# A change to a kernel

A Trainium2 kernel in raw Bass. Each change is traced through the code before it is run; then its result is given, and at the end why.

## The inputs

The reference program's inputs, by name, type and shape:

~~~text
x: float32 [8, 128, 256]
ctx_512: float32 [8, 128, 64]
L0_attn_in_proj_w: float32 [1024, 256]
L0_attn_conv_w: float32 [512, 4]
L0_attn_x_proj_w: float32 [160, 512]
L0_attn_dt_proj_w: float32 [512, 128]
L0_attn_dt_proj_b: float32 [512]
L0_attn_A_log: float32 [512, 16]
L0_attn_D: float32 [512]
L0_attn_out_proj_w: float32 [256, 512]
L0_xattn_Wq: float32 [2048, 256]
L0_xattn_w_kc_q: float32 [16, 128, 192]
L0_xattn_w_kc_kv: float32 [16, 128, 64]
L0_xattn_W_qr: float32 [16, 192, 64]
L0_xattn_W_kr: float32 [16, 64, 64]
L0_xattn_Wo: float32 [256, 2048]
L0_ffn_w_up: float32 [512, 256]
L0_ffn_w_down: float32 [256, 512]
~~~

## The kernel

This version passes the check below. Parts that the changes do not touch are left out, as marked.

~~~python
from contextlib import ExitStack
import numpy as np
import concourse.bass as bass
from concourse import mybir
F32 = mybir.dt.float32
BF16 = mybir.dt.bfloat16
ALU = mybir.AluOpType
ACT = mybir.ActivationFunctionType
AX = mybir.AxisListType
P = 128
T = 8
DM = 256
DI = 512
NST = 16
CONV = 4
# ... lines 16 to 18 left out
HQ = DQ // 2
DC = 64
FF = 512
TOK = T * P
KM = DM // P
CI = DI // P
SA = 2
AG = NST // SA
NA = 4
RING = 4
WRING = 4
MRING = 2 * (DM + DQ)
# ... lines 31 to 37 left out
Q_EPS = 1e-5
QB = 127.0
ROUND = 1.5 * 2.0 ** 23
LOG1P_LEAD = 0.005126102144397369
LOG1P = ((-1.0091787944050354, 1.054368620450876), (0.085037870813565, 1.8093737199472424),
         (1.4305584042100898, 1.6479691307745081), (2.329466771417105, 0.6592544967069442))
def need(eng, sem, count):
    if isinstance(count, int) and count <= 0:
        return
# ... lines 47 to 53 stand in the diff
        def sem(name):
            return stack.enter_context(nc.semaphore(name))
        ps = stack.enter_context(nc.psum_tensor("ps", [P, 8, 512], F32))
        Mw = sb("Mw", [P, KM, 2, NH * HQ])
        Nw = sb("Nw", [P, G, 2, 4, P])
        Pw = sb("Pw", [P, NH // 2, DM])
# ... lines 60 to 66 stand in the diff
        w_out_s = sb("w_out_s", [P, CI, DM])
        reg_a = sb("reg_a", [P, 8192])
        reg_b = sb("reg_b", [P, 12288])
        reg_c = sb("reg_c", [P, 8192])
        hc = sb("hc", [P, WRING, DI])
        yT = sb("yT", [P, CI, P])
        x_t = sb("x_t", [P, DM])
        zs_t = sb("zs_t", [P, DI])
        ud_t = sb("ud_t", [P, DI])
# ... lines 76 to 78 left out
        convw_s = sb("convw_s", [P, CI, CONV])
        mring = sb("mring", [P, 2, MRING])
# ... lines 81 to 83 left out
        fsum, wsc, rws = small[:, 0:2], small[:, 2:4], small[:, 4:6]
# ... lines 85 to 96 left out
        shift = small[:, 58:62]
        mw_flat = Mw[:, :, :, :].rearrange("p k a n -> p (k a n)")
        nw_flat = Nw[:, :, :, :, :].rearrange("p g a c n -> p (g a c n)")
        pw_flat = Pw[:, :, :].rearrange("p a m -> p (a m)")
        wo_s = mw_flat[:, 0:4096].rearrange("p (h m) -> p h m", h=NH)
        kckv_s = mw_flat[:, 4096:5120]
        wqr_s = mw_flat[0:DC, 0:3072]
        wkr_s = mw_flat[0:DC, 3072:4096]
# ... lines 105 to 125 stand in the diff
        dA = reg_b[:, 8192:12288].rearrange("p (b n d) -> p b n d", b=RING, n=SA)
        delta_r = reg_c[:, 0:4096].rearrange("p (t d) -> p t d", t=T)
        du_r = reg_c[:, 4096:8192].rearrange("p (t d) -> p t d", t=T)
# ... lines 129 to 135 stand in the diff
            return reg_b[:, off[0] - n:off[0]]
        pc = carve(1536).rearrange("p (b a c n) -> p b a c n", b=2, a=2, c=QC)
        psn = carve(1536).rearrange("p (b a c n) -> p b a c n", b=2, a=2, c=QC)
# ... lines 139 to 150 left out
        hr = carve(512)
        hT = carve(512).rearrange("p (k n) -> p k n", k=FF // P)
        x3 = carve(256)
# ... lines 154 to 160 stand in the diff
        dve_free = sem("dve_free")
# ... lines 162 to 173 stand in the diff
        st_x = sem("st_x"); st_z = sem("st_z"); st_u = sem("st_u")
# ... lines 175 to 181 stand in the diff
        nrm = sem("nrm"); kvs_s = sem("kvs_s"); kts_s = sem("kts_s"); cte = sem("cte")
        st_x1 = sem("st_x1"); om = sem("om"); ln2 = sem("ln2"); rs2 = sem("rs2"); x2_s = sem("x2_s")
        t5m = sem("t5m"); t5e = sem("t5e"); t6m = sem("t6m"); q1c = sem("q1c"); q1_s = sem("q1_s")
        t7m = sem("t7m"); t7e = sem("t7e"); t8m = sem("t8m"); relu_s = sem("relu_s"); sq_s = sem("sq_s")
        t9m = sem("t9m"); t9e = sem("t9e"); t10m = sem("t10m"); q2c = sem("q2c"); q2_s = sem("q2_s")
        t11m = sem("t11m"); t11e = sem("t11e"); xr_s = sem("xr_s")
        t12m = sem("t12m"); ln3 = sem("ln3"); rs3 = sem("rs3")
        x3_s = sem("x3_s"); out_s = sem("out_s"); deq_s = sem("deq_s")
# ... lines 190 to 212 stand in the diff
            before[job] = held.get(slot_of[job]) if job[0] != "XB" and job != ("DTR", 1) else None
            held[slot_of[job]] = job
        def pair(job):
# ... lines 216 to 221 stand in the diff
        context_of = ps[:, 7, 256:512]
        block = stack.enter_context(nc.Block())
        @block.sync
# ... lines 225 to 243 stand in the diff
            for g in range(NST // NA):
# ... lines 245 to 250 stand in the diff
            def store_gates(p):
# ... lines 252 to 300 stand in the diff
                store_x1(t - 1)
                if t == 1:
                    sp.wait_ge(side_m, side_pos[("P", 3)] + 1)
                    sp.dma_start(wqr_s, w_qr).then_inc(ld["wqr"], 16)
                    sp.dma_start(wkr_s, w_kr).then_inc(ld["wqr"], 16)
                for m in range(2, NH // 2):
                    if side_pos[("M", 2 * m - 3)] // per_step == t - 1 and side_pos[("M", 2 * m - 3)] % per_step >= 2:
                        load_m(m)
            sp.wait_ge(arg_s, AG * (T - 1))
# ... lines 310 to 316 stand in the diff
                need(sp, ln2, 4 * t - 3)
                if isinstance(t, int) and t == 0:
                    sp.wait_ge(xa_s, 1)
                sp.dma_start(x1r, x1_dram[t]).then_inc(st_x1, 16)
# ... lines 321 to 330 left out
        def _(pe):
            def mm(o, l, r, start=True, stop=True):
                return pe.matmul(o, l, r, start=start, stop=stop)
            waited = set()
            def once(s, n):
                if (s.name, n) not in waited:
                    waited.add((s.name, n))
                    pe.wait_ge(s, n)
            for j, job in enumerate(jobs):
                kind, c = job
                if before[job]:
                    who, n = freed[before[job]]
                    pe.wait_ge(act_free if who == "act" else dve_free, n)
                o = pair(job)
                of = flat(job)
                if kind in ("XA", "XB"):
                    half = int(kind == "XB")
                    once(ld["xT2" if half else "xT"], 16)
                    once(ld["wx"], 16)
                    for k in range(KM):
                        last = mm(o[:, half, :], wx_s[:, k, c * P:(c + 1) * P],
                                  xT[:, k, half * 512:(half + 1) * 512], k == 0, k == KM - 1)
                elif kind == "Z":
                    once(ld["wz"], 16)
                    for half in range(2):
                        for k in range(KM):
                            last = mm(o[:, half, :], wz_s[:, k, c * P:(c + 1) * P],
# ... lines 358 to 363 stand in the diff
                                      U[:, k, j * 2 * P:(j + 1) * 2 * P], k == 0, k == CI - 1)
                elif kind == "BCT":
                    pe.wait_ge(dve_free, freed[("BC", 0)][1])
                    once(ld["consts"], 16)
                    for i in range(2):
                        last = pe.transpose(of[:, i * P:(i + 1) * P], bcT[:, i * P:(i + 1) * P], ident[:, :])
                elif kind == "DTR":
                    once(ld["xp"], 32)
                    for k in range(CI):
                        pe.wait_ge(silu_s, CI * c + k + 1)
# ... lines 374 to 392 stand in the diff
                        t = 2 * c + i
                        for k in range(CI):
                            last = pe.transpose(o[:, i, k * P:(k + 1) * P], U[:, k, t * P:(t + 1) * P], ident[:, :])
                last.then_inc(pe_job, 1)
            pe.wait_ge(dve_free, freed[("TU", T // 2 - 1)][1])
            def side_job(j):
                job = side[j]
                kind, c = job
# ... lines 401 to 429 left out
            Y = ps[:, 4, :]
            def turn_onto(o, src, start, stop):
                return pe.matmul(o, src, ident[:, :], start=start, stop=stop, is_transpose=True,
                                 skip_group_check=True)
# ... lines 434 to 441 stand in the diff
                for c in range(CI):
                    last = turn_onto(Y[:, c * P:(c + 1) * P], hc[:, slot, c * P:(c + 1) * P], False, last_state)
# ... lines 444 to 461 left out
            pe.wait_ge(ld["wout"], 16)
# ... lines 463 to 473 left out
            def project(t, g):
                k = G * t + g
                if g == 0:
                    pe.wait_ge(x1Te, t + 1)
# ... lines 478 to 516 left out
            def context(k, t, g):
# ... lines 518 to 522 left out
                for i in range(HG // 2):
                    for e in range(2):
                        last = mm(context_of[e * DC:(e + 1) * DC, i * P:(i + 1) * P], kv_step,
                                  probT[:, g % 2, 2 * i + e, :])
# ... lines 527 to 532 stand in the diff
                for i in range(NH // 2):
                    last = mm(ps[:, 7, 0:DM], ctxT[:, i, :], Pw[:, i, :], i == 0, i == NH // 2 - 1)
# ... lines 535 to 579 left out
            def slots(t, proj, merge, ff, lag=True, scan_end=False):
                for g in range(G):
                    k = G * t + g
                    places = [{0: 7, 2: 8}, {0: 9, 2: 10}, {2: 11, 4: 12}, {0: 5, 2: 6}][g]
                    def ffn_at(place):
                        if place in places and (merge if g == 3 else ff):
# ... lines 586 to 591 stand in the diff
                        turn_x1(T - 1)
                    if merge and g == 2:
# ... lines 594 to 611 left out
            pe.wait_ge(cst, 3)
            slots(0, True, False, False, lag=False, scan_end=True)
            pe.wait_ge(ld_had, 16)
# ... lines 615 to 635 left out
        def _(act):
            def take(job):
                act.wait_ge(pe_job, pos[job] + 1)
            act.wait_ge(ld["alog"], 16)
            act.activation(a_c, a_c, ACT.Exp).then_inc(ae_s, 1)
            act.wait_ge(cst, 1)
            act.activation(spare, neghalf, ACT.Silu).then_inc(act_passed, 1)
            act.wait_ge(ld["convw"], 16)
            def half_of(v, half):
                return v[:, half * 512:(half + 1) * 512]
            def last_tap(c, half):
                take(("XB" if half else "XA", c))
                act.activation(half_of(U[:, c, :], half), half_of(flat(("XA", c)), half), ACT.Copy,
                               scale=convw_s[:, c, CONV - 1:CONV]).then_inc(tap3, 1)
            def gated(c, half):
                if half:
                    act.wait_ge(dve_free, freed[("XB", c)][1])
# ... lines 653 to 655 left out
                act.activation(u, u, ACT.Silu).then_inc(silu_s, 1)
            def gates(p):
                take(("Z", p))
                if p >= 2:
                    act.wait_ge(z_out[p % 2], 16)
                act.activation(zs_st[:, p % 2, :], flat(("Z", p)), ACT.Silu).then_inc(act_free, 1)
            def low_rank(half):
                take(("DTR", half))
                act.activation(half_of(dtr, half), half_of(flat(("DTR", half)), half), ACT.Copy).then_inc(act_free, 1)
# ... lines 665 to 673 left out
            last_tap(1, 1)
            gated(0, 1)
# ... lines 676 to 712 stand in the diff
                act.wait_ge(h_s, NST * (t - 1) + n + 1)
                need(act, y_s, NST * (t - 1) + n + 2 - WRING)
# ... lines 715 to 729 stand in the diff
            act.wait_ge(cb_s, 2)
            act.wait_ge(dve_free, freed[("TU", 0)][1])
            act.activation(hc[:, 0, :], du_r[:, 0, :], ACT.Copy, scale=cb0).then_inc(hc_s, 1)
            def take_x1(t):
                act.wait_ge(x1Tm, t + 1)
                act.activation(x1T[:, :, bass.ts(t, P)],
                               ps[:, 6, DM:2 * DM].rearrange("p (k n) -> p k n", k=KM), ACT.Copy).then_inc(x1Te, 1)
# ... lines 737 to 741 left out
            def take_side(j):
                job = side[j]
                kind, c = job
# ... lines 745 to 752 stand in the diff
                    last = act.activation(pw_flat[:, c * 2 * DM:(c + 1) * 2 * DM], o, ACT.Copy)
                elif kind == "N":
                    if c == 0:
                        act.wait_ge(ld["zero"], 16)
# ... lines 757 to 785 left out
            def take_q(k, g):
                act.wait_ge(qmm, k + 1)
                need(act, smm, k - 1)
                act.activation(qk[:, g % 2].rearrange("p i n -> p (i n)"), ps[:, 2, 0:256], ACT.Copy).then_inc(qev, 1)
            def soft(k, g):
                act.wait_ge(mx, k + 1)
                need(act, ptm, k - 1)
                for h in range(HG):
                    last = act.activation(prob[:, g % 2, h, :], scores_of[:, h % 2, h // 2, :], ACT.Exp,
                                          bias=negm[:, g % 2, h:h + 1], accum_out=sums[:, g % 2, h:h + 1])
                last.then_inc(pexp, 1)
            def take_prob(k, g):
                act.wait_ge(ptm, k + 1)
                need(act, cxm, k - 1)
                act.activation(probT[:, g % 2].rearrange("p h n -> p (h n)"), ps[:, 5, :], ACT.Copy).then_inc(pte, 1)
# ... lines 801 to 806 left out
            tail = ps[:, 6, :]
            tail16 = tail.bitcast(BF16)
            def ffn(t, step):
# ... lines 810 to 812 left out
                elif step == 9:
                    act.wait_ge(t9m, t + 1)
                    act.activation(hT.rearrange("p k n -> p (k n)"), tail, ACT.Copy).then_inc(t9e, 1)
                elif step == 7:
                    act.wait_ge(t7m, t + 1)
                    act.activation(qT16[:, 0:KM, :].rearrange("p k n -> p (k n)"), tail16[:, 0:256],
                                   ACT.Copy).then_inc(t7e, 1)
                elif step == 8:
                    act.wait_ge(t8m, t + 1)
                    act.wait_ge(deq_s, 2 * t + 1)
                    act.activation(hr, tail, ACT.Relu, scale=deq).then_inc(relu_s, 1)
                    act.wait_ge(relu_s, t + 1)
                    act.activation(hr, hr, ACT.Square).then_inc(sq_s, 1)
                elif step == 11:
                    act.wait_ge(t11m, t + 1)
                    act.activation(qT16.rearrange("p k n -> p (k n)"), tail16[:, 0:512], ACT.Copy).then_inc(t11e, 1)
# ... lines 829 to 864 left out
            for step in (5, 7, 8, 9, 11):
                ffn(T - 1, step)
# ... lines 867 to 873 stand in the diff
            pool.tensor_copy(identb[:, :], ident[:, :]).then_inc(cst, 1)
            pool.wait_ge(ld["dsk"], 16)
            for c in range(CI):
                pool.tensor_scalar(diag_d[:, c, :], ident[:, :], dsk_s[:, c:c + 1], None, ALU.mult).then_inc(diagd_s, 1)
            pool.wait_ge(ld["ctx"], 32)
            hd = DC // 2
            cos = rkv_s[:, 0:1, :].to_broadcast([P, T, DC])
            pool.tensor_tensor(kv_rows[:, :, :], ctx_s, cos, ALU.mult).then_inc(kvp, 1)
            v = kvdup[:, :, 0:DC]
            pool.tensor_tensor(v[:, :, 0:hd], ctx_s[:, :, hd:DC],
                               rkv_s[:, 1:2, 0:hd].to_broadcast([P, T, hd]), ALU.mult).then_inc(kvp, 1)
            pool.tensor_tensor(v[:, :, hd:DC], ctx_s[:, :, 0:hd],
                               rkv_s[:, 1:2, hd:DC].to_broadcast([P, T, hd]), ALU.mult).then_inc(kvp, 1)
            pool.wait_ge(kvp, 3)
            pool.tensor_tensor(kv_rows[:, :, :], kv_rows[:, :, :], v, ALU.add).then_inc(kvp, 1)
# ... lines 889 to 891 left out
            def arg(t, g):
                if isinstance(t, int) and t == 1:
                    pool.wait_ge(ld[f"abc{g * SA // NA}"], 16)
                need(pool, da_s, NST * (t - 1) + SA * (g + 1 - RING))
                pool.sem_inc(pool_passed, 1)
                pool.tensor_tensor(dA[:, g % RING], delta_r[:, bass.ds(t, 1), :].to_broadcast([P, SA, DI]),
                                   Abc[:, g * SA:(g + 1) * SA, :], ALU.mult).then_inc(arg_s, 1)
# ... lines 899 to 907 stand in the diff
                rstd_of(veps, rstd, ln1, 3 * t, rs1)
            scan_step(1)
# ... lines 910 to 915 stand in the diff
                pool.tensor_tensor(rq[:, g % 2].rearrange("p a c n -> p (a c n)"),
                                   pc[:, g % 2].rearrange("p a c n -> p (a c n)"),
                                   psn[:, g % 2].rearrange("p a c n -> p (a c n)"), ALU.add).then_inc(radd, 1)
# ... lines 919 to 927 left out
            def step_kT(t):
# ... lines 929 to 932 left out
                pool.tensor_copy(kvT_step, kvT[:, bass.ds(t, 1), :].rearrange("p t n -> p (t n)")).then_inc(kts_s, 1)
# ... lines 934 to 954 left out
        def _(dve):
            def take(job):
                dve.wait_ge(pe_job, pos[job] + 1)
            n_conv = 0
            for half in range(2):
                for c in range(CI):
                    dve.wait_ge(tap3, CI * half + c + 1)
                    take(("XB" if half else "XA", c))
                    xin = flat(("XA", c))
                    for back in range(1, CONV):
                        lag = back * P
                        lo, hi = (512, TOK) if half else (lag, 512)
                        ins = dve.scalar_tensor_tensor(
                            U[:, c, lo:hi], xin[:, lo - lag:hi - lag], convw_s[:, c, CONV - 1 - back:CONV - back],
                            U[:, c, lo:hi], ALU.mult, ALU.add)
                        if back < CONV - 1:
                            n_conv += 1
                            ins.then_inc(conv_s, 1)
# ... lines 973 to 1027 stand in the diff
            dve.tensor_copy(bc[:, :, :].rearrange("p (j i) n -> p i j n", i=2),
# ... lines 1029 to 1046 stand in the diff
                return bc[:, bass.ds(t, 1), n:n + 1].rearrange("p t n -> p (t n)")
            def state_decay(t, n):
                dve.wait_ge(da_s, NST * (t - 1) + n + 1)
                E_n = ps[:, n % RING, :]
                if isinstance(t, int) and t == 1:
                    dve.scalar_tensor_tensor(E_n, E_n, step_b(0, n), step_du(0), ALU.mult,
                                             ALU.mult).then_inc(dah_s, 1)
                    return
                dve.tensor_tensor(E_n, E_n, H[:, n, :], ALU.mult).then_inc(dah_s, 1)
            def state_add(t, n):
# ... lines 1057 to 1059 left out
                dve.scalar_tensor_tensor(H[:, n, :], step_du(t), step_b(t, n), ps[:, n % RING, :], ALU.mult,
                                         ALU.add).then_inc(h_s, 1)
            def gate(t):
# ... lines 1063 to 1065 left out
                dve.tensor_tensor(yT[:, :, :].rearrange("p c n -> p (c n)"), ps[:, 4, :], zs_t[:, :],
                                  ALU.mult).then_inc(y2_s, 1)
            def center(chain, start, xin, st, ag, ve):
# ... lines 1069 to 1073 left out
                dve.tensor_scalar(ve, ag[:, 1:2], LN_EPS, None, ALU.add).then_inc(chain, 1)
# ... lines 1075 to 1077 left out
            def norm1(t):
# ... lines 1079 to 1081 left out
                dve.tensor_scalar(x1[:, :], ps[:, 6, 0:DM], aggr[:, 0:1], rstd, ALU.subtract,
                                  ALU.mult).then_inc(x1_s, 1)
# ... lines 1084 to 1115 left out
            tail = ps[:, 6, :]
            def norm2(t):
# ... lines 1118 to 1129 left out
                dve.tensor_tensor(xh[:, P:DM], x2_new[:, 0:P], x2_new[:, P:DM], ALU.subtract).then_inc(xh_s, 1)
            def quantize(t, n, src, m, inv, de, w, chain, done):
                root = float(np.sqrt(n))
                dve.tensor_reduce(m, src, AX.X, ALU.max, apply_absolute_value=True).then_inc(chain, 1)
                dve.wait_ge(chain, 5 * t + 1)
                dve.tensor_scalar(m, m, Q_EPS * root, 1.0 / QB, ALU.max, ALU.mult).then_inc(chain, 1)
                dve.wait_ge(chain, 5 * t + 2)
                dve.reciprocal(inv, m).then_inc(chain, 1)
                dve.tensor_scalar(de, m, 1.0 / root, w, ALU.mult, ALU.mult).then_inc(deq_s, 1)
                dve.wait_ge(chain, 5 * t + 3)
                dve.tensor_scalar(qf[:, 0:n], src, inv, -QB, ALU.mult, ALU.max).then_inc(chain, 1)
                dve.wait_ge(chain, 5 * t + 4)
                dve.tensor_scalar(qf[:, 0:n], qf[:, 0:n], QB, ROUND, ALU.min, ALU.add).then_inc(chain, 1)
                dve.wait_ge(chain, 5 * t + 5)
                dve.tensor_scalar(qb16[:, 0:n], qf[:, 0:n], -ROUND, None, ALU.add).then_inc(done, 1)
            def ffn(t, step, normed=None):
# ... lines 1146 to 1160 left out
                else:
# ... lines 1162 to 1165 left out
                    dve.scalar_tensor_tensor(xpre2, tail[:, 0:DM], deq2, x2, ALU.mult, ALU.add).then_inc(ln3, 1)
            def norm3(t):
# ... lines 1168 to 1171 left out
                dve.tensor_scalar(x3, xpre2, aggr2[:, 0:1], rstd2, ALU.subtract, ALU.mult).then_inc(x3_s, 1)
            def slots(t, proj, merge, ff, lag=True, scan_end=False, maximum_first=False):
                for g in range(G):
# ... lines 1175 to 1177 left out
                    if proj:
                        rope(k, g)
# ... lines 1180 to 1185 stand in the diff
                    if early:
                        row_max(k - 1, g - 1)
                    if merge and g == 3:
                        ffn(t - 1, 6)
                    if ff and g == 1:
# ... lines 1191 to 1193 left out
                    if ff and g == 0:
                        ffn(t - 2, 9)
                    if ff and g == 2:
                        ffn(t - 2, 12, t if merge else T)
                        norm3(t - 2)
# ... lines 1199 to 1206 stand in the diff
            slots(T - 1, True, True, True, maximum_first=True)
            last = G * T - 1
            normalize(last - 1, G - 2)
# ... lines 1210 to 1235 left out
def _constants():
# ... lines 1237 to 1239 left out
    rope_q = np.stack([np.stack([pick(cos[:, :HQ]), pick(cos[:, HQ:])], 1),
# ... lines 1241 to 1250 left out
def kernel(**inputs):
# ... lines 1252 to 1258 left out
    arrays = {
        "x_fm": _tiles(x.reshape(TOK, DM).T),
        "x_tiles": c(x.transpose(0, 2, 1).reshape(T, KM, P, P).transpose(0, 2, 1, 3)),
        "wx": _tiles(w_in[:DI].T),
        "wz": _tiles(w_in[DI:].T),
        "conv_w": _tiles(a["L0_attn_conv_w"]),
        "w_xp": _tiles(a["L0_attn_x_proj_w"].T),
# ... lines 1266 to 1277 left out
        "w_up": c(_tiles(a["L0_ffn_w_up"].T).reshape(P, -1)),
        "w_dn": c(_tiles(a["L0_ffn_w_down"].T).reshape(P, -1)),
        **_constants(),
    }
    nc = bacc.Bacc("TRN2", target_bir_lowering=False, num_devices=1)
# ... lines 1283 to 1289 stand in the diff
    return r.results[0]["out"]
~~~

## The check

Each version is built for the chip and then run in the instruction-level simulator with its race detector on. The run must end, and the outputs must be finite and agree with the reference within bounds. A version can fail by a data race, a semaphore race, a deadlock, NaN or inf, wrong values, a read of memory that it has not written, or a refusal by the build. The simulator fills memory that was never written with NaN and refuses most reads of bytes that still belong to an earlier tile. The race detector takes semaphore waits and drains, with what follows from them, as order. Queue order serves between TensorE's matmuls and transposes, except in the row-tile case below; on another engine it does not order a compute instruction's write after an earlier compute instruction's read, whatever the distance. It also counts as data races, when nothing orders them, two engines on one PSUM bank and 32-partition quadrant, reads included; two matmuls from different row tiles of one tiling mode into one bank and quadrant; and two Pool instructions in which different Q7 cores both read or both write the same 16 partitions, the cores being counted from each operand's start partition. A wait on an engine's compute instruction covers its earlier compute instructions. Most reads of SBUF or PSUM bytes last written under another tensor's name are refused, padding included.

## Change 1, to the kernel above

~~~diff
--- before.py
+++ after.py
@@ -47,7 +47,7 @@
     eng.wait_ge(sem, count)
 def decoder_layer(nc, x_fm, x_tiles, wx, wz, conv_w, w_xp, w_dt, b_dt, a_log, d_skip, w_out,
                   w_q, w_kcq, w_qr, w_kr, w_kckv, w_o, ctx_kv, w_up, w_dn,
-                  ident_c, rope_q, rope_kv, had, zeros, out, zs_dram, ud_dram, x1_dram, a_dram):
+                  ident_c, rope_q, rope_kv, had, zeros, out, zs_dram, u_dram, x1_dram, a_dram):
     with ExitStack() as stack:
         def sb(name, shape, dt=F32):
             return stack.enter_context(nc.sbuf_tensor(name, shape, dt))
@@ -60,7 +60,7 @@
         ident = sb("ident", [P, P])
         identb = sb("identb", [P, P], BF16)
         wupq = sb("wupq", [P, KM, FF], BF16)
-        wdnq = sb("wdnq", [P, FF // P, DM], BF16)
+        dsk_wdn = sb("dsk_wdn", [P, DI])
         kvT = sb("kvT", [P, T, P])
         kv_rows = sb("kv_rows", [P, T, DC])
         x1T = sb("x1T", [P, KM, TOK])
@@ -105,21 +105,20 @@
         kvdup = mw_flat[:, 5120:6144].rearrange("p (t n) -> p t n", t=T)
         U = reg_b[:, 0:4096].rearrange("p (c n) -> p c n", c=CI)
         E = reg_b[:, 4096:6144].rearrange("p (s n) -> p s n", s=2)
-        ud_st = reg_b[:, 8192:10240].rearrange("p (s n) -> p s n", s=2)
-        squares = [reg_b[:, o:o + 1024] for o in (6144, 7168, 10240, 11264)]
+        squares = [[reg_b[:, o:o + 1024] for o in pair] for pair in ((6144, 8192), (7168, 9216), (10240,), (11264,))]
         xT = nw_flat[:, 0:2048].rearrange("p (k n) -> p k n", k=KM)
         wx_s = nw_flat[:, 2048:3072].rearrange("p (k n) -> p k n", k=KM)
         wz_s = nw_flat[:, 3072:4096].rearrange("p (k n) -> p k n", k=KM)
         dtr = pw_flat[:, 0:1024]
         wxp_s = pw_flat[:, 1024:1664].rearrange("p (c n) -> p c n", c=CI)
         zs_st = x1T[:, :, :]
-        bdt_bc = mring[:, 0:1, 0:DI]
+        bdt_row = mring[0:1, 0, 0:DI]
         ones = x1[:, 0:P]
         a_c = x1[:, P:P + NST * DI // P]
         wdt_s = zs_t[:, :]
         bcT = x_t[:, :]
-        diag_d = ud_t[:, :].rearrange("p (c n) -> p c n", c=CI)
-        wup_raw, wdn_raw = kvT[:, :, :].rearrange("p t n -> p (t n)"), hc[:, 2:4, :].rearrange("p s d -> p (s d)")
+        diag_d = dsk_wdn[:, :].rearrange("p (c n) -> p c n", c=CI)
+        wdnq = dsk_wdn[:, :].bitcast(BF16).rearrange("p (k m) -> p k m", k=FF // P)
         ctx_s = yT[:, :, :].rearrange("p c n -> p (c n)").rearrange("p (t d) -> p t d", t=T)
         Abc = reg_a[:, 0:NST * DI].rearrange("p (n d) -> p n d", n=NST)
         H = reg_b[:, 0:NST * DI].rearrange("p (n d) -> p n d", n=NST)
@@ -129,7 +128,8 @@
         ropeq_s = reg_a[:, 0:1536].rearrange("p (w a c n) -> p w a c n", w=2, a=2, c=QC)
         had_s = reg_a[:, 1536:1536 + P]
         x2_new = reg_a[:, 1792:1792 + DM]
-        wdn_again = reg_a[:, 2048:3072]
+        wup_raw, wdn_raw = reg_a[:, 2048:3072], reg_a[:, 3072:4096]
+        ones_ff = reg_a[:, 4096:4096 + P]
         off = [0]
         def carve(n):
             off[0] += n
@@ -154,7 +154,7 @@
         xh = carve(256)
         qb16 = carve(256).bitcast(BF16)
         qT16 = carve(256).bitcast(BF16).rearrange("p (k n) -> p k n", k=FF // P)
-        names = ("xT xT2 wx wz convw dsk bdt alog xp wqr wo ffw ctx consts wout zero abc0 abc1 abc2 abc3 m0 m1").split()
+        names = ("xT xT2 wx wz convw dsk bdt alog xp wqr wo ctx consts wout zero abc0 abc1 abc2 abc3 m0 m1").split()
         ld = {n: sem("ld_" + n) for n in names}
         pe_job = sem("pe_job")
         act_free = sem("act_free")
@@ -162,12 +162,12 @@
         tap3 = sem("tap3"); conv_s = sem("conv_s"); conv_a = sem("conv_a"); silu_s = sem("silu_s")
         abs_s = sem("abs_s"); exp_s = sem("exp_s"); ae_s = sem("ae_s"); a_out = sem("a_out")
         soft_s = sem("soft_s"); sqr_s = sem("sqr_s")
-        delta_s = sem("delta_s"); diagd_s = sem("diagd_s")
-        z_out = [sem(f"z_out{i}") for i in range(2)]; ud_out = [sem(f"ud_out{i}") for i in range(2)]
+        diagd_s = sem("diagd_s")
+        z_out = [sem(f"z_out{i}") for i in range(2)]; u_out = sem("u_out")
         side_m = sem("side_m"); side_e = sem("side_e")
         kvp = sem("kvp"); kv_ready = sem("kv_ready")
         cst = sem("cst")
-        ffs = sem("ffs"); ffq = sem("ffq")
+        ffs = sem("ffs"); ffq = sem("ffq"); ffm = sem("ffm")
         dve_passed = sem("dve_passed"); pool_passed = sem("pool_passed"); act_passed = sem("act_passed")
         arg_s = sem("arg_s"); da_s = sem("da_s"); dah_s = sem("dah_s"); h_s = sem("h_s")
         cb_s = sem("cb_s"); hc_s = sem("hc_s"); y_s = sem("y_s"); udm = sem("udm")
@@ -175,7 +175,7 @@
         y2_s = sem("y2_s")
         op_s = sem("op_s"); ln1 = sem("ln1"); rs1 = sem("rs1"); x1_s = sem("x1_s")
         x1Tm = sem("x1Tm"); x1Te = sem("x1Te"); x1_out = sem("x1_out")
-        ld_rope = sem("ld_rope"); ld_had = sem("ld_had"); ld_wdn = sem("ld_wdn")
+        ld_rope = sem("ld_rope"); ld_had = sem("ld_had"); ld_ffw = sem("ld_ffw")
         xa_s = sem("xa_s"); ropem = sem("ropem"); radd = sem("radd"); qmm = sem("qmm")
         qev = sem("qev"); smm = sem("smm"); mx = sem("mx"); pexp = sem("pexp"); ptm = sem("ptm")
         pte = sem("pte"); cxm = sem("cxm"); rcp = sem("rcp")
@@ -190,23 +190,19 @@
         lev_s = sem("lev_s"); lev2_s = sem("lev2_s"); xh_s = sem("xh_s")
         def row(kind, *cs):
             return [(kind, c) for c in cs]
-        jobs = row("XA", *range(CI)) + row("XB", *range(CI)) + row("DTR", 0) + row("DT", 0, 1) + row("FF", 0)
-        jobs += row("DTR", 1) + row("DT", 2, 3) + row("BC", 0) + row("BCT", 0) + row("UD", 0, 1) + row("Z", 0, 1)
-        jobs += row("UD", 2, 3) + row("TU", 0, 1) + row("Z", 2, 3) + row("TU", 2, 3)
-        slot_of = dict(zip(jobs, (0, 1, 2, 3, 0, 1, 2, 3, 0, 1, 2, 3, 0, 1, 2, 3, 0, 1, 2, 3, 0, 1, 2, 1, 2, 3, 0, 1, 2)))
-        by_act = ("Z", "DTR", "UD")
+        jobs = row("XA", *range(CI)) + row("XB", *range(CI)) + row("DTR", 0) + row("DT", 0) + row("BC", 0)
+        jobs += row("BCT", 0) + row("DT", 1) + row("DTR", 1) + row("TU", 0) + row("DT", 2) + row("Z", 0)
+        jobs += row("DT", 3) + row("Z", 1) + row("TU", 2, 1) + row("Z", 2) + row("TU", 3) + row("Z", 3)
+        slot_of = dict(zip(jobs, (0, 1, 2, 3, 0, 1, 2, 3, 0, 1, 3, 3, 2, 0, 0, 1, 3, 2, 0, 1, 3, 0, 1, 3)))
+        taken_by_dve = row("XB", *range(CI)) + row("BC", 0) + row("BCT", 0) + row("DT", 0) + row("TU", 0)
+        taken_by_dve += row("DT", 1, 2) + row("TU", 2, 1) + row("DT", 3) + row("TU", 3)
+        taken_by_act = row("DTR", 0, 1) + row("Z", *range(CI))
         side = row("P", *range(4)) + row("KV", 0, 1) + row("N", *range(2 * QC)) + row("M", *range(NH))
         side_pos = {job: j for j, job in enumerate(side)}
         per_step = len(side) // (T - 1)
         pos = {job: j for j, job in enumerate(jobs)}
-        freed = {}
-        tally = {"act": 0, "dve": 0}
-        for kind, c in jobs:
-            if kind == "XA":
-                continue
-            who = "act" if kind in by_act else "dve"
-            tally[who] += 1
-            freed[(kind, c)] = (who, tally[who])
+        freed = {job: ("dve", j + 1) for j, job in enumerate(taken_by_dve)}
+        freed.update({job: ("act", j + 1) for j, job in enumerate(taken_by_act)})
         before = {}
         held = {}
         for job in jobs:
@@ -216,6 +212,8 @@
             return ps[:, 2 * slot_of[job]:2 * slot_of[job] + 2, :]
         def flat(job):
             return pair(job).rearrange("p a n -> p (a n)")
+        def square(i, p):
+            return squares[i][p % len(squares[i])]
         def side_bank(job):
             return ps[:, 5 + 2 * (side_pos[job] % 2), :]
         scores_of = ps[:, 3:5, 0:256].rearrange("p e (i n) -> p e i n", i=2)
@@ -225,19 +223,17 @@
         def _(sp):
             sp.dma_start(wx_s, wx).then_inc(ld["wx"], 16)
             sp.dma_start(xT[:, :, 0:512], x_fm[:, :, 0:512]).then_inc(ld["xT"], 16)
+            sp.dma_start(convw_s[:, :, :], conv_w).then_inc(ld["convw"], 16)
             sp.dma_start(a_c, a_log.rearrange("n d -> (n d)").rearrange("(p j) -> p j", p=P)).then_inc(ld["alog"], 16)
             sp.dma_start(xT[:, :, 512:TOK], x_fm[:, :, 512:TOK]).then_inc(ld["xT2"], 16)
-            sp.dma_start(convw_s[:, :, :], conv_w).then_inc(ld["convw"], 16)
-            sp.dma_start(wz_s, wz).then_inc(ld["wz"], 16)
+            sp.dma_start(wxp_s, w_xp).then_inc(ld["xp"], 16)
+            sp.dma_start(wdt_s, w_dt).then_inc(ld["xp"], 16)
+            sp.dma_start(bdt_row, b_dt).then_inc(ld["bdt"], 16)
             sp.dma_start(ident[:, :], ident_c).then_inc(ld["consts"], 16)
             sp.dma_start(dsk_s[:, :], d_skip).then_inc(ld["dsk"], 16)
-            sp.dma_start(wxp_s, w_xp).then_inc(ld["xp"], 16)
-            sp.dma_start(wdt_s, w_dt).then_inc(ld["xp"], 16)
-            sp.dma_start(wup_raw, w_up).then_inc(ld["ffw"], 16)
-            sp.dma_start(wdn_raw, w_dn).then_inc(ld["ffw"], 16)
+            sp.dma_start(wz_s, wz).then_inc(ld["wz"], 16)
             sp.wait_ge(ae_s, 1)
             sp.dma_start(a_dram.rearrange("n d -> (n d)").rearrange("(p j) -> p j", p=P), a_c).then_inc(a_out, 16)
-            sp.dma_start(bdt_bc, b_dt.partition_broadcast(P)).then_inc(ld["bdt"], 16)
             sp.dma_start(ctx_s, ctx_kv).then_inc(ld["ctx"], 16)
             sp.dma_start(rkv_s[:, :, :], rope_kv).then_inc(ld["ctx"], 16)
             sp.wait_ge(a_out, 16)
@@ -245,6 +241,12 @@
                 sp.dma_start(Abc[:, g * NA:(g + 1) * NA, :],
                              a_dram[g * NA:(g + 1) * NA].rearrange("n d -> (n d)").partition_broadcast(P)
                              ).then_inc(ld[f"abc{g}"], 16)
+            for half in range(2):
+                sp.wait_ge(silu_s, CI * (half + 1))
+                for c in range(CI):
+                    sp.dma_start(u_dram[half * (T // 2):(half + 1) * (T // 2), :, c * P:(c + 1) * P].rearrange("t d b -> d t b"),
+                                 U[:, c, half * 512:(half + 1) * 512].rearrange("p (t b) -> p t b", t=T // 2)
+                                 ).then_inc(u_out, 16)
             sp.dma_start(w_out_s[:, :, :], w_out).then_inc(ld["wout"], 16)
             sp.dma_start(wo_s, w_o).then_inc(ld["wo"], 16)
             sp.dma_start(kckv_s, w_kckv).then_inc(ld["wo"], 16)
@@ -252,49 +254,40 @@
                 sp.wait_ge(act_free, freed[("Z", p)][1])
                 sp.dma_start(zs_dram[:, :, p * P:(p + 1) * P].rearrange("t d b -> d t b"),
                              zs_st[:, p % 2, :].rearrange("p (t b) -> p t b", t=T)).then_inc(z_out[p % 2], 16)
-            def store_skip(p):
-                sp.wait_ge(act_free, freed[("UD", p)][1])
-                sp.dma_start(ud_dram[2 * p:2 * p + 2].rearrange("t b d -> b t d"),
-                             ud_st[:, p % 2, :].rearrange("p (t d) -> p t d", t=2)).then_inc(ud_out[p % 2], 16)
             def load_m(m):
                 s = m % 2
                 if m == 0:
-                    sp.wait_ge(dve_free, freed[("DT", T // 2 - 1)][1])
+                    sp.wait_ge(pe_job, pos[("DT", T // 2 - 1)] + 1)
                 if m >= 2:
                     sp.wait_ge(side_m, side_pos[("M", 2 * m - 3)] + 1)
                 sp.dma_start(mring[:, s, 0:2 * DM], w_q[:, 2 * m:2 * m + 2, :]).then_inc(ld[f"m{s}"], 16)
                 sp.dma_start(mring[:, s, 2 * DM:MRING], w_kcq[:, 2 * m:2 * m + 2, :]).then_inc(ld[f"m{s}"], 16)
-            store_skip(0)
-            store_skip(1)
-            store_gates(0)
-            store_gates(1)
-            store_skip(2)
-            store_skip(3)
-            load_m(0)
-            load_m(1)
-            for o in ud_out:
-                sp.wait_ge(o, 16 * (T // 4))
-            sp.wait_ge(pe_job, pos[("UD", T // 2 - 1)] + 1)
+            sp.wait_ge(u_out, 16 * 2 * CI)
             def stage(t):
-                need(sp, udm, t)
-                sp.dma_start(ud_t[:, :], ud_dram[t]).then_inc(st_u, 16)
+                if t > 0:
+                    need(sp, udm, t)
+                    sp.dma_start(ud_t[:, :], u_dram[t]).then_inc(st_u, 16)
                 need(sp, y2_s, t)
-                if t == 0:
-                    store_gates(2)
-                    store_gates(3)
-                    for o in z_out:
-                        sp.wait_ge(o, 16 * (CI // 2))
                 sp.dma_start(zs_t[:, :], zs_dram[t]).then_inc(st_z, 16)
                 need(sp, op_s, t)
                 sp.dma_start(x_t[:, :].rearrange("p (k n) -> p k n", k=KM), x_tiles[t]).then_inc(st_x, 16)
             def store_x1(t):
                 sp.wait_ge(x1_s, t + 1)
                 sp.dma_start(x1_dram[t], x1[:, :]).then_inc(x1_out, 16)
+            sp.dma_start(ud_t[:, :], u_dram[0]).then_inc(st_u, 16)
+            for p in range(CI):
+                store_gates(p)
+                if p == 1:
+                    load_m(0)
+                    load_m(1)
+            for o in z_out:
+                sp.wait_ge(o, 16 * (CI // 2))
             stage(0)
-            sp.wait_ge(pe_job, pos[("Z", CI - 1)] + 1)
-            sp.dma_start(nw_flat, zeros).then_inc(ld["zero"], 16)
             for t in range(1, T):
                 stage(t)
+                if t == 1:
+                    sp.wait_ge(pe_job, pos[("Z", CI - 1)] + 1)
+                    sp.dma_start(nw_flat, zeros).then_inc(ld["zero"], 16)
                 for m in range(2, NH // 2):
                     if side_pos[("M", 2 * m - 3)] // per_step == t - 1 and side_pos[("M", 2 * m - 3)] % per_step < 2:
                         load_m(m)
@@ -310,7 +303,8 @@
             sp.wait_ge(da_s, NST * (T - 1))
             sp.dma_start(reg_a[:, 0:1536], rope_q).then_inc(ld_rope, 16)
             sp.dma_start(had_s, had).then_inc(ld_had, 16)
-            sp.dma_start(wdn_again, w_dn).then_inc(ld_wdn, 16)
+            sp.dma_start(wup_raw, w_up).then_inc(ld_ffw, 16)
+            sp.dma_start(wdn_raw, w_dn).then_inc(ld_ffw, 16)
             store_x1(T - 1)
             sp.wait_ge(x1_out, 16 * T)
             def stage_x1(t):
@@ -358,6 +352,7 @@
                                       xT[:, k, half * 512:(half + 1) * 512], k == 0, k == KM - 1)
                 elif kind == "BC":
                     for k in range(CI):
+                        pe.wait_ge(silu_s, CI + k + 1)
                         for j in range(T // 2):
                             last = mm(of[j * 2 * NST:(j + 1) * 2 * NST, 0:2 * P],
                                       wxp_s[:, k, RANK:RANK + 2 * NST],
@@ -374,19 +369,12 @@
                         last = mm(o[:, c, :], wxp_s[:, k, 0:RANK], U[:, k, c * 512:(c + 1) * 512], k == 0, k == CI - 1)
                 elif kind == "DT":
                     once(act_free, freed[("DTR", c // 2)][1])
+                    once(ld["bdt"], 16)
+                    once(cst, 2)
                     for i in range(2):
                         t = 2 * c + i
-                        last = mm(o[:, i, :], dtr[:, t * P:(t + 1) * P], wdt_s)
-                elif kind == "FF":
-                    pe.wait_ge(ffs, 2)
-                    pe.wait_ge(cst, 2)
-                    last = mm(of[:, 0:2], ones[:, :], fsum)
-                elif kind == "UD":
-                    once(diagd_s, CI)
-                    for i in range(2):
-                        t = 2 * c + i
-                        for k in range(CI):
-                            last = mm(o[:, i, k * P:(k + 1) * P], U[:, k, t * P:(t + 1) * P], diag_d[:, k, :])
+                        mm(o[:, i, :], dtr[:, t * P:(t + 1) * P], wdt_s, True, False)
+                        last = mm(o[:, i, :], ones[0:1, :], bdt_row, False, True)
                 elif kind == "TU":
                     once(ld["consts"], 16)
                     for i in range(2):
@@ -434,8 +422,10 @@
             def skip_sum(t):
                 need(pe, y2_s, t)
                 pe.wait_ge(st_u, 16 * (t + 1))
+                once(diagd_s, CI)
                 for c in range(CI):
-                    last = turn_onto(Y[:, c * P:(c + 1) * P], ud_t[:, c * P:(c + 1) * P], c == 0, False)
+                    last = pe.matmul(Y[:, c * P:(c + 1) * P], diag_d[:, c, :], ud_t[:, c * P:(c + 1) * P],
+                                     start=c == 0, stop=False, skip_group_check=True)
                 last.then_inc(udm, 1)
             def state_sum(slot, count, last_state):
                 pe.wait_ge(hc_s, count)
@@ -527,6 +517,11 @@
                 last.then_inc(cxm, 1)
             tail = ps[:, 6, :]
             tail16 = tail.bitcast(BF16)
+            def weight_sums():
+                pe.wait_ge(ffs, 2)
+                pe.wait_ge(cst, 4)
+                pe.wait_ge(x1Te, T)
+                mm(tail[:, 0:2], ones_ff, fsum).then_inc(ffm, 1)
             def merge_heads(t):
                 pe.wait_ge(cte, G * t + G)
                 need(pe, ln2, 4 * t - 3)
@@ -586,6 +581,8 @@
                             ffn(t - 1 if g == 3 else t - 2, places[place])
                     if proj:
                         project(t, g)
+                    if merge and not ff and g == 0:
+                        weight_sums()
                     if scan_end and g == 0:
                         out_proj(T - 1)
                     if scan_end and g == 1:
@@ -676,37 +673,38 @@
             last_tap(2, 1)
             gated(1, 1)
             last_tap(3, 1)
+            low_rank(0)
             gated(2, 1)
             gated(3, 1)
-            low_rank(0)
             def step_pair(buf, p):
                 return buf[:, 2 * p:2 * p + 2, :].rearrange("p t d -> p (t d)")
+            def magnitude(p):
+                take(("DT", p))
+                need(act, soft_s, len(LOG1P) * (p - 2) + 1)
+                act.activation(E[:, p % 2, :], flat(("DT", p)), ACT.Abs).then_inc(abs_s, 1)
             def squares_of(p):
                 e = E[:, p % 2, :]
-                act.wait_ge(dve_free, freed[("DT", p)][1])
-                need(act, delta_s, p - 1)
-                act.activation(e, step_pair(delta_r, p), ACT.Abs).then_inc(abs_s, 1)
                 act.wait_ge(abs_s, p + 1)
                 act.activation(e, e, ACT.Exp, scale=-1.0).then_inc(exp_s, 1)
                 if p == 0:
                     low_rank(1)
                 act.wait_ge(exp_s, p + 1)
                 for i in range(len(LOG1P)):
-                    if p >= 1:
-                        act.wait_ge(soft_s, 5 * (p - 1) + (5 if i == 0 else i + 1))
-                    act.activation(squares[i], e, ACT.Square, bias=shift[:, i:i + 1]).then_inc(sqr_s, 1)
-            def skips(p):
-                take(("UD", p))
-                if p >= 2:
-                    act.wait_ge(ud_out[p % 2], 16)
-                act.activation(ud_st[:, p % 2, :], flat(("UD", p)), ACT.Copy).then_inc(act_free, 1)
+                    q = p - len(squares[i])
+                    if q >= 0:
+                        if i == 0:
+                            act.wait_ge(dve_free, freed[("DT", q)][1])
+                        else:
+                            act.wait_ge(soft_s, len(LOG1P) * q + i + 1)
+                    act.activation(square(i, p), e, ACT.Square, bias=shift[:, i:i + 1],
+                                   scale=LOG1P_LEAD ** 0.5 if i == 0 else 1.0).then_inc(sqr_s, 1)
             def decay(t, n):
                 act.wait_ge(arg_s, AG * (t - 1) + n // SA + 1)
                 need(act, h_s, NST * (t - 1) + n + 1 - RING)
                 if t == 1 and n == 0:
                     act.wait_ge(act_free, freed[("Z", CI - 1)][1])
                 if t == 1 and n == 2:
-                    act.wait_ge(dve_free, freed[("TU", T // 2 - 2)][1])
+                    act.wait_ge(dve_free, freed[("TU", T // 2 - 1)][1])
                 act.activation(ps[:, n % RING, :], dA[:, n // SA % RING, n % SA, :], ACT.Exp,
                                scale=-1.0).then_inc(da_s, 1)
             def weigh(t, n):
@@ -715,15 +713,15 @@
                 s = NST + n
                 act.activation(hc[:, (n + 1) % WRING, :], H[:, n, :], ACT.Copy,
                                scale=bc[:, t, s:s + 1]).then_inc(hc_s, 1)
+            magnitude(0)
             squares_of(0)
-            skips(0)
-            skips(1)
+            magnitude(1)
             squares_of(1)
+            magnitude(2)
+            squares_of(2)
+            magnitude(3)
             gates(0)
             gates(1)
-            skips(2)
-            skips(3)
-            squares_of(2)
             squares_of(3)
             gates(2)
             gates(3)
@@ -745,8 +743,6 @@
                 o = side_bank(job)
                 act.wait_ge(side_m, j + 1)
                 if kind == "KV":
-                    if c == 0:
-                        act.wait_ge(ffq, 1)
                     last = act.activation(kvT[:, c * (T // 2):(c + 1) * (T // 2), :].rearrange("p t n -> p (t n)"), o,
                                           ACT.Copy)
                 elif kind == "P":
@@ -867,7 +863,7 @@
         @block.gpsimd
         def _(pool):
             for i, (a, _) in enumerate(LOG1P):
-                pool.memset(shift[:, i:i + 1], -a)
+                pool.memset(shift[:, i:i + 1], -a * LOG1P_LEAD ** 0.5 if i == 0 else -a)
             pool.memset(neghalf, -0.5).then_inc(cst, 1)
             pool.memset(ones[:, :], 1.0).then_inc(cst, 1)
             pool.wait_ge(ld["consts"], 16)
@@ -899,9 +895,7 @@
             def rstd_of(v, r, s, n, o):
                 pool.wait_ge(s, n)
                 pool.tensor_tensor(r, v, neghalf, ALU.pow).then_inc(o, 1)
-            pool.wait_ge(delta_s, T // 2)
-            for o in ud_out:
-                pool.wait_ge(o, 16 * (T // 4))
+            pool.wait_ge(dve_free, freed[("DT", T // 2 - 1)][1])
             def scan_step(t):
                 for g in range(AG):
                     arg(t, g)
@@ -910,6 +904,8 @@
             with pool.Fori(2, T) as t:
                 scan_step(t)
             rstd_of(veps, rstd, ln1, 3 * T, rs1)
+            pool.wait_ge(arg_s, AG * (T - 1))
+            pool.memset(ones_ff, 1.0).then_inc(cst, 1)
             def rope_sum(k, g):
                 pool.wait_ge(ropem, k + 1)
                 need(pool, qmm, k - 1)
@@ -973,55 +969,42 @@
                             dve.wait_ge(conv_s, n_conv)
                         else:
                             ins.then_inc(dve_free if half else conv_a, 1)
-            dve.wait_ge(ld["ffw"], 32)
-            dve.tensor_reduce(fsum[:, 0:1], wup_raw, AX.X, ALU.add, apply_absolute_value=True).then_inc(ffs, 1)
-            dve.tensor_reduce(fsum[:, 1:2], wdn_raw, AX.X, ALU.add, apply_absolute_value=True).then_inc(ffs, 1)
+            def weight_sums():
+                dve.wait_ge(ld_ffw, 32)
+                dve.tensor_reduce(fsum[:, 0:1], wup_raw, AX.X, ALU.add, apply_absolute_value=True).then_inc(ffs, 1)
+                dve.tensor_reduce(fsum[:, 1:2], wdn_raw, AX.X, ALU.add, apply_absolute_value=True).then_inc(ffs, 1)
             def weight_scales():
-                take(("FF", 0))
-                dve.tensor_scalar(wsc, flat(("FF", 0))[:, 0:2], 1.0 / (FF * DM), Q_EPS, ALU.mult,
-                                  ALU.max).then_inc(dve_free, 1)
-                dve.wait_ge(dve_free, freed[("FF", 0)][1])
+                dve.wait_ge(ffm, 1)
+                dve.tensor_scalar(wsc, ps[:, 6, 0:2], 1.0 / (FF * DM), Q_EPS, ALU.mult, ALU.max).then_inc(ffs, 1)
+                dve.wait_ge(ffs, 3)
                 dve.reciprocal(rws, wsc).then_inc(ffs, 1)
-                dve.wait_ge(ffs, 3)
+                dve.wait_ge(ffs, 4)
             def ternary(i, raw, dst):
-                n = 3 + 2 * i
+                n = 4 + 2 * i
                 dve.tensor_scalar(raw, raw, rws[:, i:i + 1], -1.0, ALU.mult, ALU.max).then_inc(ffs, 1)
                 dve.wait_ge(ffs, n + 1)
                 dve.tensor_scalar(raw, raw, 1.0, ROUND, ALU.min, ALU.add).then_inc(ffs, 1)
                 dve.wait_ge(ffs, n + 2)
                 dve.tensor_scalar(dst.rearrange("p k n -> p (k n)"), raw, -ROUND, None, ALU.add).then_inc(ffq, 1)
-            def biased(p):
-                take(("DT", p))
-                dve.tensor_tensor(delta_r[:, 2 * p:2 * p + 2, :], pair(("DT", p)),
-                                  bdt_bc.to_broadcast([P, 2, DI]), ALU.add).then_inc(dve_free, 1)
             def step_pair(buf, p):
                 return buf[:, 2 * p:2 * p + 2, :].rearrange("p t d -> p (t d)")
             def softplus(p):
-                acc = squares[0]
-                e = E[:, p % 2, :]
+                acc = square(0, p)
                 for i, (_, b) in enumerate(LOG1P):
                     dve.wait_ge(sqr_s, len(LOG1P) * p + i + 1)
                     if i == 0:
-                        dve.tensor_scalar(acc, acc, b * b, LOG1P_LEAD, ALU.add, ALU.mult).then_inc(soft_s, 1)
+                        dve.scalar_tensor_tensor(acc, acc, b * b * LOG1P_LEAD, E[:, p % 2, :], ALU.add,
+                                                 ALU.mult).then_inc(soft_s, 1)
                     else:
-                        dve.scalar_tensor_tensor(acc, squares[i], b * b, acc, ALU.add, ALU.mult).then_inc(soft_s, 1)
-                    dve.wait_ge(soft_s, 5 * p + i + 1)
-                dve.tensor_tensor(e, e, acc, ALU.mult).then_inc(soft_s, 1)
-                dve.wait_ge(soft_s, 5 * p + 5)
-                delta = step_pair(delta_r, p)
-                dve.scalar_tensor_tensor(delta, delta, 0.0, e, ALU.max, ALU.add).then_inc(delta_s, 1)
+                        dve.scalar_tensor_tensor(acc, square(i, p), b * b, acc, ALU.add, ALU.mult).then_inc(soft_s, 1)
+                    dve.wait_ge(soft_s, len(LOG1P) * p + i + 1)
+                dve.scalar_tensor_tensor(step_pair(delta_r, p), flat(("DT", p)), 0.0, acc, ALU.max, ALU.add
+                                         ).then_inc(dve_free, 1)
             def step_inputs(p):
                 take(("TU", p))
-                dve.wait_ge(delta_s, p + 1)
+                dve.wait_ge(dve_free, freed[("DT", p)][1])
                 dve.tensor_tensor(step_pair(du_r, p), flat(("TU", p)), step_pair(delta_r, p), ALU.mult
                                   ).then_inc(dve_free, 1)
-            dve.wait_ge(ld["bdt"], 16)
-            biased(0)
-            biased(1)
-            weight_scales()
-            ternary(0, wup_raw, wupq[:, :, :])
-            biased(2)
-            biased(3)
             take(("BC", 0))
             dve.tensor_copy(bcT, flat(("BC", 0))[:, 0:2 * P]).then_inc(dve_free, 1)
             take(("BCT", 0))
@@ -1029,18 +1012,18 @@
                             flat(("BCT", 0))[:, 0:2 * P].rearrange("p (i j n) -> p i j n", i=2, n=2 * NST)
                             ).then_inc(dve_free, 1)
             softplus(0)
-            dve.wait_ge(dve_free, freed[("BCT", 0)][1])
+            step_inputs(0)
             dve.tensor_tensor(cb_n[:, :], bc[:, 0, 0:NST], bc[:, 0, NST:2 * NST], ALU.mult).then_inc(cb_s, 1)
             softplus(1)
             dve.wait_ge(cb_s, 1)
             dve.tensor_reduce(cb0, cb_n[:, :], AX.X, ALU.add).then_inc(cb_s, 1)
-            step_inputs(0)
             softplus(2)
+            step_inputs(2)
             step_inputs(1)
             softplus(3)
-            step_inputs(2)
             step_inputs(3)
             dve.wait_ge(dve_free, freed[("TU", T // 2 - 1)][1])
+            dve.wait_ge(u_out, 16 * 2 * CI)
             def step_du(t):
                 return du_r[:, bass.ds(t, 1), :].rearrange("p t d -> p (t d)")
             def step_b(t, n):
@@ -1180,6 +1163,13 @@
                     if scan_end and g == 0:
                         norm1_stats(T - 1)
                         norm1(T - 1)
+                    if scan_end and g == 2:
+                        weight_sums()
+                    if merge and not ff and g == 1:
+                        weight_scales()
+                        ternary(0, wup_raw, wupq[:, :, :])
+                    if merge and not ff and g == 2:
+                        ternary(1, wdn_raw, wdnq)
                     if merge and g == 2:
                         norm2(t - 1)
                     early = maximum_first and g == 3
@@ -1199,8 +1189,6 @@
             gate(T - 1)
             dve.wait_ge(ld_rope, 16)
             slots(0, True, False, False, lag=False, scan_end=True)
-            dve.wait_ge(ld_wdn, 16)
-            ternary(1, wdn_again, wdnq[:, :, :])
             slots(1, True, True, False)
             with dve.Fori(2, T - 1) as t:
                 slots(t, True, True, True)
@@ -1283,7 +1271,7 @@
     args = [nc.dram_tensor(n, v.shape, F32, kind="ExternalInput").ap() for n, v in arrays.items()]
     args.append(nc.dram_tensor("out", (T, P, DM), F32, kind="ExternalOutput").ap())
     args += [nc.dram_tensor(n, (T, P, w), F32, kind="Internal").ap()
-             for n, w in (("zs_dram", DI), ("ud_dram", DI), ("x1_dram", DM))]
+             for n, w in (("zs_dram", DI), ("u_dram", DI), ("x1_dram", DM))]
     args.append(nc.dram_tensor("a_dram", (NST, DI), F32, kind="Internal").ap())
     decoder_layer(nc, *args)
     r = run_bass_kernel_spmd(nc, [arrays], core_ids=[0])
~~~

### Trace

1. The diff, in order.
- `ud_dram` becomes `u_dram`; `wdnq` tensor is replaced by `dsk_wdn` [P,512] F32, which now backs `diag_d` and, bitcast, `wdnq`.
- `ud_st` is removed; `squares` become two buffers for i=0,1 and one for i=2,3. `bdt_row` is one row of `mring`. `wup_raw`, `wdn_raw`, `ones_ff` move to `reg_a` 2048..4224.
- Semaphores: `ffw`, `delta_s`, `ud_out`, `ld_wdn` go; `u_out`, `ffm`, `ld_ffw` come.
- `jobs`, `slot_of`, `freed` are rewritten.
- SP: load order, 8 stores of U, `stage`, `store_gates`.
- PE: BC waits, DT bias matmul, `skip_sum` with `diag_d`, `weight_sums`.
- ACT: `magnitude`, `squares_of`, order. Pool: shift scale, waits, `ones_ff`. DVE: softplus, weight sums and ternaries.

2. Slots. The jobs zip as XA0-3: 0-3, XB0-3: 0-3, DTR0:0, DT0:1, BC:3, BCT:3, DT1:2, DTR1:0, TU0:0, DT2:1, Z0:3, DT3:2, Z1:0, TU2:1, TU1:3, Z2:0, TU3:1, Z3:3. That is 24 jobs and 24 slots.
`before`: DTR0←XB0, DT0←XB1, BC←XB3, BCT←BC, DT1←XB2, DTR1 is exempt (slot 0 also DTR0, half 1 goes to the other bank), TU0←DTR1, DT2←DT0, Z0←BCT, DT3←DT1, Z1←TU0, TU2←DT2, TU1←Z0, Z2←Z1, TU3←TU2, Z3←TU1.

3. Release counts. DVE list: XB0-3 =1..4, BC 5, BCT 6, DT0 7, TU0 8, DT1 9, DT2 10, TU2 11, TU1 12, DT3 13, TU3 14. DVE program: BC copy, BCT copy, softplus0 (7), step_inputs(0) 8, softplus1 9, softplus2 10, step_inputs(2) 11, step_inputs(1) 12, softplus3 13, step_inputs(3) 14. They match. ACT list: DTR0 1, DTR1 2, Z0..3 3..6. The ACT program has low_rank(0), low_rank(1) inside squares_of(0), gates 0,1,2,3. They match.

4. Does the front deadlock? ACT: magnitude(0) needs DT0 (pos 9), behind DTR0 and low_rank(0). PE order: DTR0, DT0, BC (needs XB3 freed and silu 8), BCT (DVE 5), DT1, DTR1, TU0. ACT squares_of(0): abs, exp, low_rank(1) needs DTR1, pos 13, after DT1 whose bank needs XB2; reached. DT1 needs DTR0 evacuated; fine. magnitude(1) then takes DT1. squares_of(1): i=0, q=-1 for two-deep; i=2,q=0 waits soft_s 3; soft of 0 proceeds. magnitude(2): DT2 needs DT0 freed (7): softplus(0) done on DVE; `need soft_s 4*0+1`, fine. DVE step_inputs(0) needs TU0, which needs DTR1 evacuated by ACT (act 2): done earlier. squares_of(2): i=0 q=0 waits dve_free 7; i=1 q=0 soft 2; i=2 q=1 soft 7; softplus(1) uses sqr_s 5..8 from squares_of(1). Closed. magnitude(3): DT3 needs DT1 freed 9, PE order is TU0, DT2, Z0 (BCT), DT3: fine. soft_s 5.
gates(0): Z0; gates(1): Z1 after TU0 freed. squares_of(3): i=0 q=1 dve 9; i=1 soft 4+2=6; i=2 q=2 waits soft 11. softplus(2) waits sqr 9..12, all issued in squares_of(2). DVE after softplus(2): step_inputs(2) takes TU2 ← DT2 freed 10: own previous. PE after Z1: TU2. TU1 ← Z0 freed act 3. gates(0) done. step_inputs(1) after. softplus(3): sqr 13..16; squares_of(3) follows gates(1), which needs PE at Z1; fine. gates(2) waits z_out[0] 16: SP store_gates(0), which follows `u_out` wait and the `ud_t` load. u_out depends on silu 8 only. gates(3) needs Z3 ← TU1 freed 12. No cycle.

5. E reuse. magnitude(2) writes E[0] while softplus(0) i=0 reads it: soft_s ≥ 1 is the wait; ACT's own squares_of(0) also read E[0], program order earlier; an ACT write after an ACT read needs a completion wait. `soft_s` ≥ 1 implies sqr_s ≥ 1 only, yet squares i=1..3 of p=0 read e. Before magnitude(2), ACT ran squares_of(1), whose i=3 waited soft_s 4, and DVE's fourth waited sqr_s 4. That covers p=0's reads. For magnitude(3) over E[1]: squares_of(2) i=3 waited soft 8 and so sqr_s 8. Closed.
Squares: square(0,p) at 6144, 8192; square(1,p) 7168, 9216; 10240, 11264. acc of q is also read by the final op, covered by the dve_free wait. Sizes are disjoint. `dA` at 8192..12288 is Pool's: it waits DT3 freed (13), after softplus 3. Pool's wait also covers all ACT writes through sqr.

6. Does U survive? U occupies reg_b 0..4096 and H overlays 0..8192. DVE waits `u_out` 256 = 16*2*4*2: 2 halves × 4 stores = 8 × 16 = 128 and `16*2*CI` = 128. Equal. PE TU reads are done by dve_free 14. DVE H writes follow. H over E and squares (6144..8192): ACT squares_of(3) read E, writes done via sqr. Closed.
`u_dram` store sources are post-silu: silu_s counts 4 then 8; ACT order is gated(0..3,0), then half 1. The silu_s count order is the same as in PE's DTR wait `CI*c+k+1`. u_dram[t] layout is [512 d? ]: u_dram is (T,P,DI) with the slice [t, d-index over P, c*P..] rearranged "t d b -> d t b": stored as [t, d, c*P+b], so ud_t[d, c*P+b] is U^T-free, channels on partitions.

7. skip_sum: out = lhsT.T @ rhs = diag_d (diagonal) @ ud_t[d,b] = D·U with channels d on partitions and tokens free. Before, ud_t held [b, d] for each t and was passed as the stationary operand of a transpose, giving [d,b]. Orientation agrees. `start=c==0` clears the bank; other c chunks overwrite. Subsequent `turn_onto` transposes fp32 accumulate as they did with start False; the earlier first op was itself such. A transpose in fp32 added onto a matmul's region uses the same bits. Closed.

8. `diag_d` over `dsk_wdn`: written by Pool, `diagd_s` 4, PE `once`. Later `wdnq` bf16 [P,4,256] = 1024 bf16 = 512 F32. Written by ternary(1), in slots(1) g=2; its reader before is skip_sum(T-1), whose order comes through y_s and gate. `wdnq` is the same tensor name. PE's ffn read in slots 2 waits ffq presumably in an unseen line (535-579); ffq still totals 2.
`ud_t` and `diag_d` no longer alias, so the early `ud_t` load has no earlier tenant.

9. bias: `bdt_row = mring[0:1,0,0:512]`, loaded by SP from `b_dt`; before it was `b_dt.partition_broadcast(P)` into `[P,1,DI]`. Is b_dt's shape 1-D [512] or [1,512]? `partition_broadcast(P)` on a 1-D array yields [P,512], against a destination of [P,1,512] formed by `mring[:, 0:1, 0:DI]`. That matches in shape if b_dt is [1,512]: broadcast gives [P,1,512]. The new destination [1,512] matches [1,512] precisely; the array line is left out. Element count agrees either way.
`ones[0:1,:]` stationary K=1, M=128, rhs [1,512]; `ones` is x1, memset, cst 2. Start partitions are 0; K=128 and K=1 matmuls into one bank: are those different row tiles of one tiling mode? K=1 uses row tile at 0 of a 32-row mode, K for wdt is RANK (≤32). Same row group at 0. Closed. load_m(0) overwrites bdt_row after pe_job past DT3. load_m(0) waits only that, and bdt_row has no other reader.

10. `ones` in x1: overwritten by norm1 much later. a_c in x1 P..: ae_s, a_out unchanged. bdt PE wait `once(ld["bdt"],16)`.

11. wdt_s = zs_t; stage(0) loads zs_t after z_out both 32, which follow Z3, after DT3. x_t = bcT, read by BCT; stage loads it after. yT (ctx_s) unchanged. The zero load now sits after stage(1), which needs `udm`≥1, `y2_s`≥1, `op_s`≥1. Does step 0 depend on side jobs N ("zero")? PE side jobs start at t=1 (per_step = len/(T-1)): ACT's N c==0 waits ld zero. stage(1)'s udm 1, y2_s 1 and op_s 1 come from t=0 out_proj, which may be issued on PE inside step 1; P jobs precede N, and side has P 4, KV 2, N.. in per_step. The sizes settle it: 4096 = NH·256 gives NH=16, 1536 gives QC=3, so `side` has 4+2+6+16 = 28 jobs and `per_step` = 4. Step 1 runs P0-3 only; the first N is in step 2, so the later zero load is not circular: N already depends on `wqr`, loaded after `store_x1(0)`.

12. Correction to step 9: `wxp_s` 640 = 4×160 with 2·NST = 32 gives RANK=128. The wdt matmul is full height and the K=1 matmul has row start 0; they are not two row tiles of one mode, so queue order serves.

13. PSUM hand-over to the scan. Banks 0,1 (slot 0): last Z2 on ACT itself. Banks 2,3: TU3, ACT waits dve 14 at n=2. Bank 4 (slot 2): DT3, PE waits dve 14. Banks 6,7 (slot 3): Z3 on ACT; `state_sum` waits `hc_s`, incremented after gates(3), and that wait covers earlier ACT instructions. The exact call order of side jobs is left out.

14. Weight path. SP loads `wup_raw`/`wdn_raw` after arg_s 56. `cst`: neghalf 1, ones 2, identb 3, ones_ff 4. Pool memsets ones_ff after `arg_s` 56. PE writes bank 6 after `x1Te` T, so norm1 and take_x1 have read it. DVE reads at `ffm` 1. Does the next bank-6 writer race that read? FFN step 5 needs norm2's `xh_s`, issued after weight_scales on DVE. ffs counts: 2, 3, 4, then 5,6 and 7,8; n = 4 and 6 agree. Quantize follows both ternaries, so PE's use of either weight is ordered through `q1_s`.

15. Algebra: Square with scale √L and bias -a√L gives L(e-a)²; adding b²L and multiplying by e reproduces the lead factor. Final op: max(x,0)+acc, one PSUM input. `cb_n` lost its BCT wait, but step_inputs(0) waited dve_free 7, covering 6.

16. Forecast: no fault found. The riskiest access is H over U's bytes while the u_dram stores read them, closed by `dve.wait_ge(u_out, 16 * 2 * CI)`; next is bank 6 in `weight_sums`, closed by `pe.wait_ge(x1Te, T)`. The remaining doubt is in left-out lines. A pass is expected.

Verdict before the run: it passes the check (chance of passing: 77 in 100).

### Result

The version passed the check.

## Why change 1 passed

A near version failed with a data race:

~~~text
RaceCondition: Single-core race (core 0)
READ(reg_b) without proper synchronization with prior op WRITE(reg_b) which is Activation instruction #18, but this READ is only synchronized with Activation instructions through #17.
Prior Instruction I-1911 : ACT Activation wait:S[dve_free]>=3 out=[dt.float32@reg_b_set+2560:[[12288, 128], [1, 512]]] in=[dt.float32@reg_b_set+2560:[[12288, 128], [1, 512]], 0, 1, 0] func=ActivationFunctionType.Silu  update:S[silu_s]++1
[cut]
~~~

From that version to this one:

~~~diff
--- before.py
+++ after.py
@@ -353,4 +353,5 @@
                 elif kind == "BC":
                     for k in range(CI):
+                        pe.wait_ge(silu_s, CI + k + 1)
                         for j in range(T // 2):
                             last = mm(of[j * 2 * NST:(j + 1) * 2 * NST, 0:2 * P],
~~~

It holds because `BC` now waits for the activations it reads. Before the change, `DTR` 1 preceded `BC` in PE's `jobs`, and its `pe.wait_ge(silu_s, CI * c + k + 1)` (5 to 8 for c = 1) covered both. Change 1 puts `BC` 0 ahead of `DTR` 1. Of ACT's counts PE has by then met only silu 1 to 4, from `DTR` 0, and `act_free` 1 for `DT` 0. Yet `BC` reads both halves of every `U[:, k]`, so the added `pe.wait_ge(silu_s, CI + k + 1)` is what orders it.

The near version lacks exactly that line. Its message names ACT #18, a Silu at reg_b + 2560, that is c = 2, half 1 (2·1024 + 512), waiting `dve_free`>=3: `gated(2, 1)`. The reader was synchronized only through #17. Counted from 1, with the left-out lines 665 to 673 taken as the other taps and gates, #17 is `low_rank(0)`, now placed between `last_tap(3, 1)` and `gated(2, 1)`; its `act_free` is what `DT` 0 waits for. The printed part of the message does not name the reader; the one-line difference makes it the `BC` matmul, likely at k = 2.

The rule comes from the message and the check: a read of ACT's write needs a wait or an explicit drain, or what follows from them, that reaches that write. The Trainium skill's overview likewise says engines synchronize only through semaphores.

The trace in hindsight. The forecast was right. Step 4 met the deciding wait, "BC (needs XB3 freed and silu 8)", but only as a deadlock input; no step asked what would happen without it, and step 16 ranked `u_out` and bank 6 as riskier.

False words: step 4, "u_out depends on silu 8 only": SP first waits `ae_s` 1 and `a_out` 16. Step 6, "u_out 256": 128, set right in that step. Step 9, "RANK (≤32)": 128, set right in step 12. Step 11, `udm` 1 and `y2_s` 1 "come from t=0 out_proj": `udm` is incremented by `skip_sum` on PE and `y2_s` by `gate` on DVE.

Step 8's "presumably" on `ffq` is a guess, with step 14 giving another order. Steps 11 and 13 lean on the left-out side schedule. The pass settles these doubts for the simulator, not for a chip.

To carry over. When jobs on one engine are reordered, list the waits an earlier job made on behalf of later ones, and check that a job moved ahead of those waits makes its own wait for every half it reads that no wait still before it covers.
